# A change to a kernel

A Trainium2 kernel in raw Bass. Each change is traced through the code before it is run; then its result is given, and at the end why.

## The inputs

The reference program's inputs, by name, type and shape:

~~~text
L0_attn_a_x: float32 [16, 256, 128]
L0_attn_a_Wq: float32 [128, 128]
L0_attn_a_bq: float32 [128]
L0_attn_a_Wk: float32 [128, 128]
L0_attn_a_bk: float32 [128]
L0_attn_a_Wv: float32 [128, 128]
L0_attn_a_bv: float32 [128]
L0_attn_b_w_tor: float32 [128, 128]
L0_attn_b_b_tor: float32 [128]
L0_attn_b_in_proj_w: float32 [384, 128]
L0_attn_b_in_proj_b: float32 [384]
L0_attn_b_out_w: float32 [128, 128]
L0_attn_b_out_b: float32 [128]
L0_ffn_Wr: float32 [128, 8]
L0_ffn_Wg: float32 [8, 128, 512]
L0_ffn_Wu: float32 [8, 128, 512]
L0_ffn_Wd: float32 [8, 512, 128]
~~~

## The kernel

This version passes the check below. Parts that the changes do not touch are left out, as marked.

~~~python
from contextlib import ExitStack
import numpy as np
import concourse.bass as bass
from concourse import mybir
F32 = mybir.dt.float32
F32R = mybir.dt.float32r
BF16 = mybir.dt.bfloat16
I32 = mybir.dt.int32
U32 = mybir.dt.uint32
ALU = mybir.AluOpType
ACT = mybir.ActivationFunctionType
X = mybir.AxisListType.X
P = 128
ROWS, POSITIONS, D = 16, 256, 128
TOKENS = ROWS * POSITIONS
TILES = TOKENS // P
# ... lines 17 to 26 left out
REGION = TOKENS + P
STEPS = 71
BEHIND = 3
SPARE = STEPS - TOPK * TOKENS // P
# ... lines 31 to 34 left out
def constants():
# ... lines 36 to 50 left out
    c[:, C_TAIL:C_HEAD] = 2 * (TOKENS + np.arange(EXPERTS + SPARE) * P + p[:, None])
# ... lines 52 to 115 left out
def setup(k, d):
# ... lines 117 to 122 left out
    with ExitStack() as ctx:
# ... lines 124 to 164 left out
        def _(dve):
# ... lines 166 to 187 left out
            nc.vector.tensor_tensor(bias[:, :], psB[:, 2:3], cols[:, V:V + 1], ALU.add).then_inc(bias_there, 1)
            nc.vector.tensor_tensor(k.cols[:, 3:4], psB[:, 1:2], cols[:, K:K + 1], ALU.add).then_inc(bias_there, 1)
            nc.vector.tensor_scalar(k.cols[:, 2:3], psB[:, 0:1], cols[:, Q:Q + 1], SCALE, ALU.add, ALU.mult)
# ... lines 191 to 200 left out
            nc.vector.tensor_tensor(row[:, :], row[:, :], psB[:, P:2 * P], ALU.add).then_inc(parted, 1)
# ... lines 202 to 216 left out
def make_table(k, dve, r, ps):
# ... lines 218 to 225 left out
    then(nc.vector.tensor_scalar(r.tiles_i[:, :], r.count_i[:, :], P - 1, None, ALU.add))
    then(nc.vector.tensor_scalar(r.tiles_i[:, :], r.tiles_i[:, :], 7, None, ALU.arith_shift_right))
    then(nc.vector.tensor_copy(r.tiles_f[:, :], r.tiles_i[:, :]))
    nc.vector.tensor_scalar(r.jump[:, :], r.tiles_f[:, :], -float(P), float(REGION), ALU.mult, ALU.add)
    then(nc.vector.tensor_tensor_scan(r.upto[:, :], r.tiles_f[:, :], k.tails[:, 0, 0:EXPERTS], 0.0, ALU.add, ALU.add))
# ... lines 231 to 234 left out
    then(nc.vector.tensor_reduce(k.step_expert[:, :], r.past[:, :, :], X, ALU.add))
    then(nc.vector.tensor_tensor(r.past[:, :, :], r.past[:, :, :], r.jump[:, :].unsqueeze(1).to_broadcast(wide), ALU.mult))
    then(nc.vector.tensor_reduce(r.row_f[:, :], r.past[:, :, :], X, ALU.add))
    then(nc.vector.scalar_tensor_tensor(r.row_f[:, :], steps, float(P), r.row_f[:, :], ALU.mult, ALU.add))
# ... lines 239 to 242 left out
    nc.vector.scalar_tensor_tensor(k.table[:, :, 1], r.capped[:, 0:STEPS + BEHIND], float(EXPERTS),
                                   r.capped[:, BEHIND:STEPS + 2 * BEHIND], ALU.mult, ALU.add)
def counted(k, tag, *names):
    return [k.sem(f"{tag}_{x}") for x in names]
def first_layer(k, d):
# ... lines 248 to 268 left out
    with ExitStack() as ctx:
# ... lines 270 to 304 left out
        def _(sp):
# ... lines 306 to 325 left out
            for e in range(0, EXPERTS, 2):
                end = sp.value_load(r.count_i[0:1, e:e + 1], min_val=0, max_val=TOKENS)
# ... lines 328 to 332 left out
        def _(pool):
# ... lines 334 to 337 left out
            def root1(c):
                pool.wait_ge(moments, c + 1)
                nc.gpsimd.tensor_scalar(root_in[c][:, 0, :], mom[c][:, :, 1], EPS, None, ALU.add)
# ... lines 341 to 346 left out
            def root2(c):
# ... lines 348 to 350 left out
                nc.gpsimd.tensor_scalar(root_in2[u][:, 0, :], mom2[u][:, :, 1], EPS, None, ALU.add)
# ... lines 352 to 357 left out
            def bias_values(c):
                pool.wait_ge(normed, c + 1)
                tile = k.stream[:, c * BATCH:(c + 1) * BATCH, 0:D]
                nc.gpsimd.tensor_tensor(tile, tile, k.rows[:, :].unsqueeze(1).to_broadcast([P, BATCH, D]), ALU.add)\
# ... lines 362 to 543 left out
        def _(dve):
# ... lines 545 to 593 left out
            def residual(p):
# ... lines 595 to 597 left out
                nc.vector.tensor_tensor(tile, mix[p % 2][:, :, :], tile, ALU.add).then_inc(summed, 1)
# ... lines 599 to 608 left out
            def route(c):
# ... lines 610 to 627 left out
                nc.vector.tensor_tensor(both[u][:, 0:BATCH, :], hot[u][:, :, 0, :], hot[u][:, :, 1, :], ALU.add).then_inc(picked, 1)
            def count(c):
# ... lines 630 to 633 left out
                with nc.allow_low_precision(reason="whole numbers up to 64"):
                    nc.vector.tensor_reduce(both[1 - u][:, BATCH, :], both[u][:, :, :].rearrange("p t e -> p e t"), X, ALU.add)\
# ... lines 636 to 642 left out
            def find_places(c):
                u = c % 2
                dve.wait_ge(weighed, 3 * c + 3)
                nc.vector.scalar_tensor_tensor(k.stream[:, c * BATCH:(c + 1) * BATCH, D + 3], rise[u][:, :], -1.0,
                                               k.stream[:, c * BATCH:(c + 1) * BATCH, D + 2], ALU.add, ALU.mult)
                dve.wait_ge(spotted, c + 1)
                with nc.allow_low_precision(reason="one term of each sum is not zero, a whole number"):
                    nc.vector.tensor_reduce(place[:, c * BATCH:(c + 1) * BATCH, :], spot[:, :, :, :], X, ALU.add)\
                        .then_inc(placed, 1)
            def weigh(c):
                u = c % 2
                dve.wait_ge(risen2, c + 1)
                nc.vector.tensor_scalar(total[u][:, :], rise[u][:, :], 1.0, None, ALU.add).then_inc(weighed, 1)
# ... lines 656 to 689 left out
        def _(act):
# ... lines 691 to 779 left out
            for e in range(1, EXPERTS, 2):
                end = act.value_load(r.count_i[0:1, e:e + 1], min_val=0, max_val=TOKENS)
                act.dma_start(d.routed[bass.ds(end + e * REGION, P), :], k.tails[:, e, :]).then_inc(tails, 16)
def second_layer(k, d):
# ... lines 784 to 803 left out
    with ExitStack() as ctx:
# ... lines 805 to 845 left out
        def _(sp):
# ... lines 847 to 856 left out
            for e in range(0, EXPERTS, 2):
                end = sp.value_load(r.count_i[0:1, e:e + 1], min_val=0, max_val=TOKENS)
# ... lines 859 to 861 left out
        def _(pool):
# ... lines 863 to 866 left out
            def root1(c):
                u = c % 2
                pool.wait_ge(moments, c + 1)
                nc.gpsimd.tensor_scalar(root_in[u][:, 0, :], mom[u][:, :, 1], EPS, None, ALU.add)
# ... lines 871 to 1104 left out
        def _(dve):
# ... lines 1106 to 1113 left out
            def join(c):
# ... lines 1115 to 1117 left out
                nc.vector.tensor_tensor(tile, kept[:, c, :, :], outs[c % 2][:, :, 0:D], ALU.add).then_inc(half_joined, 1)
                dve.wait_ge(half_joined, c + 1)
                nc.vector.tensor_tensor(tile, tile, outs[c % 2][:, :, D:2 * D], ALU.add).then_inc(joined, 1)
# ... lines 1121 to 1132 left out
            def measure2(c):
# ... lines 1134 to 1145 left out
                nc.vector.tensor_scalar(root_in2[u][:, :], mom2[u][:, :, 1], EPS, None, ALU.add).then_inc(moments2, 1)
# ... lines 1147 to 1170 left out
            def add_map(c):
                dve.wait_ge(mapped, c + 1)
                tile = k.stream[:, c * BATCH:(c + 1) * BATCH, 0:D]
                nc.vector.tensor_tensor(tile, psP[0].rearrange("p (t c) -> p t c", c=D), tile, ALU.add).then_inc(summed, 1)
# ... lines 1175 to 1178 left out
            def route(c):
# ... lines 1180 to 1197 left out
                nc.vector.tensor_tensor(both[u][:, 0:BATCH, :], hot[u][:, :, 0, :], hot[u][:, :, 1, :], ALU.add).then_inc(picked, 1)
            def count(c):
# ... lines 1200 to 1203 left out
                with nc.allow_low_precision(reason="whole numbers up to 64"):
                    nc.vector.tensor_reduce(both[1 - u][:, BATCH, :], both[u][:, :, :].rearrange("p t e -> p e t"), X, ALU.add)\
# ... lines 1206 to 1220 left out
            def find_places(c):
                u = c % 2
                dve.wait_ge(weighed, 3 * c + 3)
                nc.vector.scalar_tensor_tensor(k.stream[:, c * BATCH:(c + 1) * BATCH, D + 3], rise[u][:, :], -1.0,
                                               k.stream[:, c * BATCH:(c + 1) * BATCH, D + 2], ALU.add, ALU.mult)
                dve.wait_ge(spotted, c + 1)
                with nc.allow_low_precision(reason="one term of each sum is not zero, a whole number"):
                    nc.vector.tensor_reduce(place[:, c * BATCH:(c + 1) * BATCH, :], spot[:, :, :, :], X, ALU.add)\
                        .then_inc(placed, 1)
            def weigh(c):
                u = c % 2
                dve.wait_ge(risen2, c + 1)
                nc.vector.tensor_scalar(total[u][:, :], rise[u][:, :], 1.0, None, ALU.add).then_inc(weighed, 1)
# ... lines 1234 to 1273 left out
        def _(act):
# ... lines 1275 to 1329 left out
            def out_side(c, w):
                o = 2 * c + w
                act.wait_ge(mixed, o + 1)
                if o >= 1:
                    act.wait_ge(flipped, o)
                nc.scalar.activation(side[:, :], psO, ACT.Copy).then_inc(mixed_copied, 1)
            def rise_gap(c):
                act.wait_ge(gap_scaled, c + 1)
                nc.scalar.activation(rise[c % 2][:, :], less[c % 2][:, :], ACT.Exp).then_inc(risen2, 1)
            act.wait_ge(cleared, 2)
            for c in range(-3, QUADS + 3):
                if 0 <= c + 2 < QUADS:
                    out_xT(c + 2)
                if 0 <= c < QUADS:
                    out_v(c)
                    rise_up(c, 0, 0)
                    rise_up(c, 0, 1)
                if 0 <= c - 1 < QUADS:
                    out_side(c - 1, 0)
                if 0 <= c - 3 < QUADS:
                    rise_gap(c - 3)
                if 0 <= c - 2 < QUADS:
                    out_back(c - 2)
                if 0 <= c + 2 < QUADS:
                    out_k(c + 2)
                if 0 <= c + 3 < QUADS:
                    normalise1(c + 3)
                if 0 <= c - 2 < QUADS:
                    out_x2T(c - 2)
                if 0 <= c - 1 < QUADS:
                    out_side(c - 1, 1)
                if 0 <= c < QUADS:
                    rise_up(c, 1, 0)
                if 0 <= c + 2 < QUADS:
                    out_q(c + 2)
                if 0 <= c < QUADS:
                    rise_up(c, 1, 1)
            act.wait_ge(table_sem, 1)
            for e in range(1, EXPERTS, 2):
                end = act.value_load(r.count_i[0:1, e:e + 1], min_val=0, max_val=TOKENS)
                act.dma_start(d.routed[bass.ds(end + e * REGION, P), :], k.tails[:, e, :]).then_inc(tails, 16)
def experts(k, d, layer):
    nc = k.nc
    tag = "ab"[layer]
    sem = lambda name, per=1: Signal(k.sem(f"moe_{tag}_{name}"), per)
    turned, high, low, gated, upped, glowing, hidden = (sem(x) for x in ("turned", "high", "low", "gated", "upped", "glowing", "hidden"))
    crossed, crossed_copied, downed, out_ready = sem("crossed"), sem("crossed_copied"), sem("downed"), sem("out_ready")
    loaded = [k.sem(f"moe_{tag}_loaded{u}") for u in range(4)]
    placed, weighed, normed = sem("placed"), sem("weighed"), sem("normed")
    stored = [k.sem(f"moe_{tag}_stored{u}") for u in range(2)]
    psG, psU = k.bank[0:2], k.bank[2:4]
    psH, psX, psY = k.bank[4], k.bank[5:7], k.bank[7]
    FIRST, PASSES = 4, (STEPS - 6) // 4
    with ExitStack() as ctx:
        sb = lambda name, shape, dt=F32: ctx.enter_context(nc.sbuf_tensor(f"moe_{tag}_{name}", shape, dt))
        rows = [sb(f"rows{u}", [P, ROW]) for u in range(4)]
        place = [sb(f"place{u}", [P, 1], U32) for u in range(4)]
        other = [sb(f"other{u}", [P, 1]) for u in range(4)]
        weight = [sb(f"weight{u}", [P, 1]) for u in range(4)]
        hi = [sb(f"hi{u}", [P, P], F32R) for u in range(2)]
        lo = [sb(f"lo{u}", [P, P], F32R) for u in range(2)]
        glow = [sb(f"glow{u}", [P, HIDDEN]) for u in range(2)]
        hid = [sb(f"hid{u}", [P, HIDDEN]) for u in range(2)]
        hidT = [sb(f"hidT{u}", [P, HIDDEN]) for u in range(2)]
        out = [sb(f"out{u}", [P, D]) for u in range(2)]
        block = ctx.enter_context(nc.Block(no_gpsimd_drain=True))
        @block.sync
        def _(sp):
            def step(n, s):
                row = sp.value_load(k.table[0:1, bass.ds(n, 1), 0:1].rearrange("p a c -> p (a c)"), min_val=0, max_val=REGION_ROWS - P)
                if s >= 4:
                    weighed.before(sp, n, 4)
                    settle(k, sp)
                u = s % 4
                sp.dma_start(rows[u][:, :], d.routed[bass.ds(row, P), :]).then_inc(loaded[u], 16)
            loop(sp, step, FIRST, 4, PASSES, STEPS)
        @block.gpsimd
        def _(pool):
            def step(n, s):
                u = s % 2
# ... lines 1410 to 1416 stand in the diff
        @block.tensor
        def _(pe):
            for x in (turned, gated, upped, crossed, downed):
                x.start(pe)
            def turn(n, s):
                u = s % 2
                normed.wait(pe, n)
                low.before(pe, n, 2)
                nc.tensor.transpose(psX[u][:, 0:P], rows[s % 4][:, 0:D], k.ident).then_inc(turned.sem, 1)
            def experts_of(n):
                both = pe.value_load(k.table[0:1, bass.ds(n, 1), 1:2].rearrange("p a c -> p (a c)"),
                                     min_val=0, max_val=EXPERTS * EXPERTS - 1)
                return both % EXPERTS, both // EXPERTS
            def up(n, s, e):
                u = s % 2
                w = lambda j, part: k.wgu[:, bass.ds(e, 1), j, part, :].rearrange("p a c -> p (a c)")
                low.wait(pe, n)
                for j, (ps, done) in enumerate(((psG, gated), (psU, upped))):
                    for i, (x, part) in enumerate(((hi, 0), (hi, 1), (lo, 0))):
                        last = nc.tensor.matmul(ps[u][:, :], x[u][:, :], w(j, part), start=i == 0, stop=i == 2)
                    last.then_inc(done.sem, 1)
            def cross(n, s):
                u = s % 2
                hidden.wait(pe, n)
                crossed_copied.before(pe, n, 1)
                for c in range(CHUNKS):
                    last = nc.tensor.transpose(psH[:, c * P:(c + 1) * P], hid[u][:, c * P:(c + 1) * P], k.ident)
                last.then_inc(crossed.sem, 1)
            def down(n, s, e):
                u = s % 2
                crossed_copied.wait(pe, n)
                out_ready.before(pe, n, 1)
                for c in range(CHUNKS):
                    last = nc.tensor.matmul(psY[:, 0:D], hidT[u][:, c * P:(c + 1) * P],
                                            k.wd[:, bass.ds(e, 1), c, :].rearrange("p a c -> p (a c)"),
                                            start=c == 0, stop=c == CHUNKS - 1)
                last.then_inc(downed.sem, 1)
            def keep_warm(times):
                for _ in range(times):
                    nc.tensor.matmul(psY.rearrange("p (t c) -> p t c", c=P), k.ones[:, :],
                                     k.ones[:, :].unsqueeze(1).to_broadcast([P, CHUNKS, P]), start=True, stop=True)
            keep_warm(6)
            turn(0, 0)
            turn(1, 1)
            keep_warm(3)
            def step(n, s):
                if 2 <= s + 1 < STEPS:
                    turn(n + 1, s + 1)
                if 2 <= s < STEPS + 2:
                    cross(n - 2, s - 2)
                raised, lowered = experts_of(n)
                if BEHIND <= s:
                    down(n - BEHIND, s - BEHIND, lowered)
                if s < STEPS:
                    up(n, s, raised)
            loop(pe, step, FIRST, 4, PASSES, STEPS + BEHIND)
        @block.scalar
        def _(act):
            nc.scalar.activation(k.warm[:, 4:8], k.warm[:, 0:4], ACT.Silu)
            for x in (high, glowing, crossed_copied, normed):
                x.start(act)
            def normalise(n, s):
                row = rows[s % 4]
                act.wait_ge(loaded[s % 4], (n - s % 4) * 4 + 16)
                nc.scalar.activation(row[:, 0:D], row[:, 0:D], ACT.Identity, bias=row[:, D + 5:D + 6], scale=row[:, D + 4:D + 5])\
                    .then_inc(normed.sem, 1)
            def halve(n, s):
                u = s % 2
                turned.wait(act, n)
                nc.scalar.activation(hi[u][:, :], psX[u][:, 0:P], ACT.Copy).then_inc(high.sem, 1)
            normalise(0, 0)
            normalise(1, 1)
            halve(0, 0)
            halve(1, 1)
            normalise(2, 2)
            def step(n, s):
                if s < STEPS:
                    gated.wait(act, n)
                    nc.scalar.activation(glow[s % 2][:, :], psG[s % 2][:, :], ACT.Silu).then_inc(glowing.sem, 1)
                if s + 2 < STEPS:
# ... lines 1497 to 1505 left out
        def _(dve):
# ... lines 1507 to 1512 left out
            def find_places(n, s):
                v = s % 4
                turned.wait(dve, n)
                if s >= 4:
                    dve.wait_ge(stored[s % 2], (n - s % 2) * 8 - 16)
# ... lines 1518 to 1520 left out
                nc.vector.scalar_tensor_tensor(place[v][:, :], rows[v][:, D + 1:D + 2], k.step_expert[:, bass.ds(n, 1)],
                                               rows[v][:, D:D + 1], ALU.not_equal, ALU.add).then_inc(placed.sem, 1)
            def weigh(n, s):
                v = s % 4
                placed.wait(dve, n)
                nc.vector.tensor_tensor(weight[v][:, :], other[v][:, :], rows[v][:, D + 2:D + 3], ALU.add).then_inc(weighed.sem, 1)
            def give(n, s):
                u = s % 2
                downed.wait(dve, n)
                emptied(dve, stored[u], n, s, 16)
# ... lines 1531 to 1547 left out
def combine(k, d):
# ... lines 1549 to 1551 left out
    stored = k.sem("join_stored")
    with ExitStack() as ctx:
# ... lines 1554 to 1559 left out
        def give(eng, n):
            eng.wait_ge(joined, n + 1)
            eng.dma_start(crossed(d.out, n, BATCH), sums[:, n, :, :].rearrange("p t c -> p (t c)"))\
                .then_inc(stored, 16)
        @block.sync
        def _(sp):
# ... lines 1566 to 1569 left out
            sp.wait_ge(stored, 16 * QUADS)
        @block.scalar
        def _(act):
# ... lines 1573 to 1576 left out
            act.wait_ge(stored, 16 * QUADS)
        @block.vector
        def _(dve):
            for n in range(QUADS):
                dve.wait_ge(loaded[n], 16)
                nc.vector.tensor_tensor(sums[:, n, :, :], k.stream[:, n * BATCH:(n + 1) * BATCH, 0:D], outs[n][:, :, 0:D], ALU.add)\
                    .then_inc(half_joined, 1)
                dve.wait_ge(half_joined, n + 1)
                nc.vector.tensor_tensor(sums[:, n, :, :], sums[:, n, :, :], outs[n][:, :, D:2 * D], ALU.add).then_inc(joined, 1)
# ... lines 1586 to 1599 left out
def kernel(**inputs):
# ... lines 1601 to 1609 left out
    given = {
        "x": a["x"].reshape(TOKENS, D),
# ... lines 1612 to 1629 left out
    d.expert = scratch("expert_out", (2 * (TOKENS + (EXPERTS + SPARE) * P), D), F32)
    d.outputs = d.expert[0:2 * TOKENS, :].rearrange("(t j) c -> t (j c)", j=TOPK)
    d.kept = scratch("kept", (TOKENS, D), F32)
    d.out = nc.dram_tensor("out", (TOKENS, D), _mybir.dt.float32, kind="ExternalOutput").ap()
# ... lines 1634 to 1636 left out
~~~

## The check

Each version is built for the chip and then run in the instruction-level simulator with its race detector on. The run must end, and the outputs must be finite and agree with the reference within bounds. A version can fail by a data race, a semaphore race, a deadlock, NaN or inf, wrong values, a read of memory that it has not written, or a refusal by the build. The simulator fills memory that was never written with NaN and refuses most reads of bytes that still belong to an earlier tile.

## Change 1, to the kernel above

~~~diff
--- before.py
+++ after.py
@@ -1410,7 +1410,7 @@
                 out_ready.wait(pool, n)
                 settle(k, pool)
                 pool.indirect_dma_start(d.expert[:, :], bass.IndirectOffsetOnAxis(ap=place[s % 4][:, 0:1], axis=0),
-                                        out[u][:, :], None).then_inc(stored[u], 16)
+                                        out[u][:, :], None, bounds_check=2*TOKENS-1, oob_is_err=False).then_inc(stored[u], 16)
             loop(pool, step, FIRST, 4, PASSES, STEPS)
             for u in range(2):
                 pool.wait_ge(stored[u], 16 * ((STEPS + 1 - u) // 2))
~~~

### Trace

1. The diff has one hunk, in `experts`, Pool block, `step`. The indirect scatter from `out[u]` (SBUF, [128, 128] F32) to `d.expert[:, :]` gains `bounds_check=2*TOKENS-1, oob_is_err=False`. The increment `.then_inc(stored[u], 16)`, the index tile `place[s % 4][:, 0:1]` and the waits stay. No buffer, bank or shape is added.

2. Numbers: TOKENS = 16*256 = 4096, so 2*TOKENS = 8192 and the bound is 8191. `d.expert` has `2 * (TOKENS + (EXPERTS + SPARE) * P)` rows. SPARE = 71 - TOPK*4096/128; TOPK = 2 fits `rearrange("(t j) c -> t (j c)", j=TOPK)`, so SPARE = 71 - 64 = 7. Rows 8192 and above are the dump area for padding.

3. Which indices exceed 8191? `c[:, C_TAIL:C_HEAD] = 2 * (TOKENS + np.arange(EXPERTS + SPARE) * P + p[:, None])` gives padding tokens a base of 8192 or more. `find_places` forms `place` as (row[D+1] not_equal step_expert) + row[D]. The not_equal term is 0 or 1, so a real token t at base 2t lands at 2t or 2t+1, at most 2*4095+1 = 8191. A padding row lands at 8192 or higher. The bound separates them exactly if it is inclusive, which the "-1" form suggests: 8191 is the last legal index.

4. Is the bound a row index or an element index? With axis 0 the index counts rows of 128 elements; `place` holds row numbers. In elements the limit would be 8191/128, about row 63, and nearly every write would drop. The natural meaning for an axis-0 offset is the index along that axis. The Trainium skill does not say; the printed lines give no cause to read it as elements.

5. Does a dropped row leave anything unread-but-needed? Readers of the output: `d.outputs = d.expert[0:2 * TOKENS, :]`, only the first 8192 rows. `join` and `combine` read `outs`, laid out as [.., 2*D] rows, the shape of `d.outputs`. Rows from 8192 up are outside that view, so skipping their writes leaves no needed NaN. No printed line reads them.

6. Does every real row still get written? Each of the 8192 (token, choice) pairs has one index from 0 to 8191, all within the bound. Duplicates do not arise from the bound.

7. Does the semaphore still reach its count? `pool.wait_ge(stored[u], 16 * ((STEPS + 1 - u) // 2))`: u=0 gives 16*36 = 576, u=1 gives 16*35 = 560, from 36 and 35 scatters. `find_places` at s=4, n=4 waits (4-0)*8-16 = 16, one completion. At n=70, u=0: 560-16 = 544 = 34 completions. The scatter is SWDGE, where the Trainium skill's DMA page says all 16 engines post the +1 whatever the transfer shape. Could dropping all rows of a tile lose the increment? The increment belongs to the DMA, not to a data row; a wholly padding tile (the spare steps near the end) therefore still counts. `oob_is_err=False` makes the skip silent instead of an error, so the padding tiles do not trip an out-of-bounds refusal.

8. Are operands legal? The call is on Pool, indirect scatter, destination DRAM, index U32 [128,1] SBUF; these are unchanged. `2*TOKENS-1` is a Python integer, and TOKENS is a module name defined above the function. Is the bound consistent with the tensor? 8191 is below the row count, which exceeds 8192, so a builder check against the shape has room. Bound handling may take a Pool register or constant inside a dynamic loop of PASSES = (71-6)//4 = 16; one constant on one engine is small demand, though the loop helpers are left out.

9. Races: does the change add an access? Fewer rows are written, and `out[u]` and `place[s % 4]` are read as before. `out_ready.wait(pool, n)` still precedes the scatter, and `emptied(dve, stored[u], n, s, 16)` still guards the refill of `out[u]`. The count of `stored[u]` per trip is unchanged, so no wait becomes ambiguous.

10. Weighing: the riskiest point is the dropped padding rows, closed by `d.expert[0:2 * TOKENS, :]`, which is all that is consumed, and by the 2*4095+1 = 8191 maximum. The residual doubt is how the bound argument is lowered inside the runtime loop. The forecast is a pass.

Verdict before the run: it passes the check (chance of passing: 85 in 100).

### Result

The version passed the check.

## Why change 1 passed

A near version produced NaN or inf:

~~~text
NonfiniteError: expert_out has 131072 nan elements, 100%
~~~

From that version to this one:

~~~diff
--- before.py
+++ after.py
@@ -1411,5 +1411,5 @@
                 settle(k, pool)
                 pool.indirect_dma_start(d.expert[:, :], bass.IndirectOffsetOnAxis(ap=place[s % 4][:, 0:1], axis=0),
-                                        out[u][:, :], None, compute_op=ALU.add).then_inc(stored[u], 16)
+                                        out[u][:, :], None, bounds_check=2*TOKENS-1, oob_is_err=False).then_inc(stored[u], 16)
             loop(pool, step, FIRST, 4, PASSES, STEPS)
             for u in range(2):
~~~

The scatter in `experts` is the only printed writer of `d.expert`. No printed line fills that scratch tensor first, and the simulator fills unwritten memory with NaN. Two things could break it: a bound that drops a needed row, or a scatter that reads its destination.

The bound is `2*TOKENS-1` = 8191. `find_places` adds a 0 or 1 (`ALU.not_equal`) to column D. With a base of 2t, which the printed lines only imply, a real token reaches at most 2*4095+1 = 8191. Padding bases come from `2 * (TOKENS + np.arange(EXPERTS + SPARE) * P + p[:, None])`, at least 8192. Dropped rows are never consumed, because `d.outputs = d.expert[0:2 * TOKENS, :]` ends before them. `oob_is_err=False` makes the drop silent.

The near version had `compute_op=ALU.add` in the same call. The rule, from the DMA skill page, is that an accumulate reads its destination and writes it later. Here the destination was NaN, and NaN plus a value is NaN, hence `expert_out has 131072 nan elements, 100%`. That count is smaller than the whole tensor (8192*128 = 1048576 in the used rows alone); it likely belongs to one access. This version overwrites instead, so every needed row becomes finite.

The trace in hindsight. The forecast was right. Steps 3 and 5 decided it: the bound falls between 8191 and 8192, and only the first 8192 rows are consumed. The recount holds: 36 and 35 scatters give 576 and 560; the wait at n=70 is 560-16 = 544, or 34 completions.

Steps 3 and 6 rest on left-out lines for the base 2t and for how the tail constants reach column D. Step 4 guessed row units and step 3 an inclusive bound; the pass supports both in the simulator, since otherwise needed rows would likely stay NaN. Step 7's view that a fully dropped tile still increments `stored[u]` agrees with the run ending. On the chip these points are not run.

To carry over. When a scatter into unfilled scratch gains a bound or a compute op, check that the largest needed index passes the bound, that the dropped rows have no reader, and that the write does not read its destination.
